# A change to a kernel

A Trainium2 kernel in raw Bass for eight cores. Each change is traced through the code before it is run; then its result is given, and at the end why.

## The inputs

From the reference program:

~~~python
kernel_name = 'mk_adj_resnorm_d1_adj_r2_9a4e15'
_drawn_inputs = setup_inputs
def setup_inputs(seed: int=0):
    np.random.seed(seed)
    _w = jnp.asarray
    def _rec_inputs():
        import jax
        import jax.numpy as jnp
        _gk = jax.random.key(seed)
        x = 7.22e-05 + 1 * jax.random.normal(jax.random.fold_in(_gk, 1), (128, 128, 512), jnp.float32)
        _a = jax.random.bernoulli(jax.random.fold_in(_gk, 2), 0.03125, (128, 128, 128))
        _a = jnp.logical_or(_a, jnp.eye(128, dtype=bool))
        adj = _a.astype(jnp.int32)
        return (x, adj)
    x, adj = _rec_inputs()
    def _L0_gnn_setup():
        import jax, jax.numpy as jnp
        import numpy as np
        import math
        D_MODEL = 512
        N_HEADS = 16
        D_HEAD = D_MODEL // N_HEADS
        B, S = (4, 1024)
        key = jax.random.key(seed)
        ks = jax.random.split(key, 10)
        x = jax.random.normal(ks[0], (B, S, D_MODEL), dtype=jnp.float32)
        mask = jax.random.randint(ks[1], (B, S, S), 0, 2, dtype=jnp.int32)
        eye = jnp.eye(S, dtype=jnp.int32)[None]
        mask = jnp.maximum(mask, eye)
        std = 1.0 / math.sqrt(D_MODEL)
        Wq = jax.random.normal(ks[2], (D_MODEL, D_MODEL), dtype=jnp.float32) * std
        Wk = jax.random.normal(ks[3], (D_MODEL, D_MODEL), dtype=jnp.float32) * std
        Wv = jax.random.normal(ks[4], (D_MODEL, D_MODEL), dtype=jnp.float32) * std
        Wo = jax.random.normal(ks[5], (D_MODEL, D_MODEL), dtype=jnp.float32) * std
        bq = jnp.zeros((D_MODEL,), dtype=jnp.float32)
        bk = jnp.zeros((D_MODEL,), dtype=jnp.float32)
        bv = jnp.zeros((D_MODEL,), dtype=jnp.float32)
        bo = jnp.zeros((D_MODEL,), dtype=jnp.float32)
        return {'x': x, 'mask': mask, 'Wq': Wq, 'bq': bq, 'Wk': Wk, 'bk': bk, 'Wv': Wv, 'bv': bv, 'Wo': Wo, 'bo': bo}
    _L0_gnn_all = _L0_gnn_setup()
    _L0_gnn_in = {k: v for k, v in _L0_gnn_all.items() if k in ('Wq', 'bq', 'Wk', 'bk', 'Wv', 'bv', 'Wo', 'bo')}
    del _L0_gnn_all
    return {'x': x, 'adj': adj, 'L0_gnn_Wq': _L0_gnn_in['Wq'], 'L0_gnn_bq': _L0_gnn_in['bq'], 'L0_gnn_Wk': _L0_gnn_in['Wk'], 'L0_gnn_bk': _L0_gnn_in['bk'], 'L0_gnn_Wv': _L0_gnn_in['Wv'], 'L0_gnn_bv': _L0_gnn_in['bv'], 'L0_gnn_Wo': _L0_gnn_in['Wo'], 'L0_gnn_bo': _L0_gnn_in['bo']}
def setup_inputs(seed=0):
    import zlib
    import numpy as np
    out = dict(_drawn_inputs(seed))
    spreads = {'L0_gnn_bq': (0.0, 0.1),
     'L0_gnn_bk': (0.0, 0.1),
     'L0_gnn_bv': (0.0, 0.1),
     'L0_gnn_bo': (0.0, 0.1)}
    factors = {}
    for name, (base, spread) in spreads.items():
        noise = np.random.default_rng([zlib.crc32(name.encode()), seed]).standard_normal(out[name].shape)
        drawn = base * np.exp(spread * noise) if base else spread * noise
        out[name] = jnp.asarray(drawn.astype(out[name].dtype))
    for name, factor in factors.items():
        out[name] = (out[name] * factor).astype(out[name].dtype)
    return out
~~~

## The kernel

This version passes the check below. Parts that the changes do not touch are left out, as marked.

~~~python
from contextlib import ExitStack
import concourse.bass as bass
import numpy as np
from concourse import mybir
ALU = mybir.AluOpType
ACT = mybir.ActivationFunctionType
F32 = mybir.dt.float32
F32R = mybir.dt.float32r
I32 = mybir.dt.int32
AX_X = mybir.AxisListType.X
NCORES = 8
P = 128
GB = 4
DH = 32
MASKED = -3.0e38
EPS = 1e-5
def gnn_attention(nc, xT, x, adj, Wk, Wq, Wv, Wo, bkqv, bo, out):
    NB, S, D = x.shape
    KC = D // P
    H = D // DH
    HC = H // KC
    TOK = GB * S
    NG = NB // GB
    SCALE = float(DH) ** -0.5
    assert S == P and KC == GB == HC == 4 and NB % GB == 0 and NG >= 2 and NG % 2 == 0
    NU = NG * KC
    K, Q, V, O = range(4)
    A, B = range(2)
    FIRST = ((K, 0), (Q, 0))
    ROW_SLOTS = 8
    V_SLOTS = 7
    OT_SLOTS = 6
    LAST = NU - 1
    BLK = 32
    FINAL = NB - GB
    ADDED = FINAL + 2
    SHIFTED = FINAL - 3
    WARM_UP = 9
    with ExitStack() as ctx:
        def sb(name, shape, dt=F32):
            return ctx.enter_context(nc.sbuf_tensor(name, shape, dt))
        def bank(name, shape):
            return ctx.enter_context(nc.psum_tensor(name, shape, F32))
        def sem(name):
            return ctx.enter_context(nc.semaphore(name))
        w_hi = [sb(f"w{w}_hi", [P, KC, D], F32R) for w in "kqvo"]
        w_lo = [sb(f"w{w}_lo", [P, KC, D], F32R) for w in "kqvo"]
        x_raw = sb("x_raw", [P, 2, TOK])
        w_raw = sb("w_raw", [P, D])
        xT_hi = [sb(f"xT_hi{i}", [P, KC, TOK], F32R) for i in range(2)]
        xT_lo = [sb(f"xT_lo{i}", [P, KC, TOK], F32R) for i in range(2)]
        k_all = sb("k_all", [P, 2, TOK])
        q_all = sb("q_all", [P, 2, TOK])
        v = sb("v", [P, V_SLOTS, D])
        probs = [sb(f"probs{i}", [P, H, S]) for i in range(2)]
        turned_probs = sb("turned_probs", [P, 2, P // BLK, GB // 2, HC, BLK])
        probsT = sb("probsT", [P, H, S])
        oT_hi = sb("oT_hi", [P, OT_SLOTS, TOK], F32R)
        oT_lo = sb("oT_lo", [P, OT_SLOTS, TOK], F32R)
        rows = sb("rows", [P, ROW_SLOTS, D])
        adj_in = sb("adj_in", [P, GB, S], I32)
        mask_add = sb("mask_add", [P, 2, GB, S])
        ident = sb("ident", [P, P])
        ident_r = sb("ident_r", [P, P], F32R)
        bias_cols = sb("bias_cols", [P, 3 * KC])
        scaled_bias = sb("scaled_bias", [P, KC])
        bo_all = sb("bo_all", [P, D])
        neg_max = sb("neg_max", [P, 2, H])
        exp_sum = sb("exp_sum", [P, 2, H])
        inv_sum = sb("inv_sum", [P, 2, H])
        moments = sb("moments", [P, GB, 6])
        mean_var = sb("mean_var", [P, GB, 2])
        var_eps = sb("var_eps", [P, GB])
        rstd = sb("rstd", [P, GB])
        shift = sb("shift", [P, GB])
        minus_half = sb("minus_half", [P, 2])
        eps = sb("eps", [P, 2])
        scores = bank("scores", [P, HC, GB * S])
        pT_bank = [bank(f"pT_bank{i}", [P, HC * S]) for i in range(2)]
        kq_bank = bank("kq_bank", [P, TOK])
        oy_bank = bank("oy_bank", [P, TOK])
        x_loaded = [[sem(f"x{i}_loaded{c}") for c in range(KC)] for i in range(2)]
        half_loaded = [[sem(f"first{n}_half_loaded{i}") for i in range(2)] for n in range(len(FIRST))]
        half_hi = [sem(f"first{n}_half_hi") for n in range(len(FIRST))]
        half_lo = [sem(f"first{n}_half_lo") for n in range(len(FIRST))]
        w_loaded = [[sem(f"w{w}_loaded{i}") for i in range(KC)] for w in "kqvo"]
        biases_loaded, bo_loaded = sem("biases_loaded"), sem("bo_loaded")
        adj_loaded = [sem(f"adj_loaded{i}") for i in range(GB)]
        rows_loaded = [sem(f"rows_loaded{i}") for i in range(ROW_SLOTS)]
        rows_stored = [sem(f"rows_stored{i}") for i in range(ROW_SLOTS)]
        cleared, ident_ready = sem("cleared"), sem("ident_ready")
        w_hi_ready = [sem(f"w{w}_hi_ready") for w in "kqvo"]
        w_lo_ready = [sem(f"w{w}_lo_ready") for w in "kqvo"]
        xT_hi_ready = sem("xT_hi_ready")
        xT_lo_first, xT_lo_ready = sem("xT_lo_first"), sem("xT_lo_ready")
        k_done, k_ready = sem("k_done"), sem("k_ready")
        q_done, q_ready = sem("q_done"), sem("q_ready")
        scores_done, masked, max_ready = sem("scores_done"), sem("masked"), sem("max_ready")
        exp_ready, inv_ready, probs_ready = sem("exp_ready"), sem("inv_ready"), sem("probs_ready")
        late_ready, pT_done, pT_ready = sem("late_ready"), sem("pT_done"), sem("pT_ready")
        turned, moved = sem("turned"), [sem(f"moved{i}") for i in range(2)]
        bias_ready = sem("bias_ready")
        mask_ready, v_done, v_ready = sem("mask_ready"), sem("v_done"), sem("v_ready")
        o_done, o_hi_ready, o_lo_ready = sem("o_done"), sem("o_hi_ready"), sem("o_lo_ready")
        y_done, bo_added, y_added = sem("y_done"), sem("bo_added"), sem("y_added")
        moments_ready, mean_ready = sem("moments_ready"), sem("mean_ready")
        var_ready, rstd_ready, normed = sem("var_ready"), sem("rstd_ready"), sem("normed")
        rows_hi_ready, rows_lo_ready = sem("rows_hi_ready"), sem("rows_lo_ready")
        shift_ready, final_normed = sem("shift_ready"), sem("final_normed")
        def w_staged(w, i):
            if w == V:
                return probs[1][:, HC * i:HC * (i + 1), :].rearrange("p h k -> p (h k)")
            if w < V and i < 2:
                return probs[0][:, HC * (2 * i + w):HC * (2 * i + w + 1), :].rearrange("p h k -> p (h k)")
            if w < V:
                return rows[:, GB, :] if (w, i) == (Q, 3) else v[:, GB + 2 * (i - 2) + w, :]
            return (rows[:, GB + 1, :], x_raw[:, 0, :], x_raw[:, 1, :], w_raw[:])[i]
        def half_block(i):
            return slice(i * D // 2, (i + 1) * D // 2)
        def bias(w, c):
            return bias_cols[:, KC * w + c:KC * w + c + 1]
        def x_staged(g, c):
            if g == 0:
                return probsT[:, HC * c:HC * (c + 1), :].rearrange("p h q -> p (h q)")
            return rows[:, c, :] if g == 1 else x_raw[:, c % 2, :]
        def v_batch(u, slot):
            r = u % KC
            if u < 2:
                b = 2 * u + slot
            elif u <= KC + 1:
                b = u + 2 if slot == A else NB
            elif r == 0:
                b = u + 1 + slot
            elif slot == A and r in (1, 3):
                b = u + 1 + (r == 1)
            else:
                return None
            return b if b < NB else None
        def o_batch(u, slot):
            r = u % KC
            if u > KC and ((r == 1 and slot == B) or r == 2 or (r == 3 and slot == B)):
                return u - 5 + (slot == B and r > 1)
            return None
        def filled_before(u, slot):
            for w in range(u - 1, -1, -1):
                if v_batch(w, slot) is not None:
                    return v_ready, v_batch(w, slot) + 1
                if o_batch(w, slot) is not None:
                    return y_added, o_batch(w, slot) + 1
            return None
        def o_batches(u):
            return [o_batch(u, slot) for slot in (A, B) if o_batch(u, slot) is not None]
        def o_bank(b, slot=None):
            if b < FINAL - 1:
                return pT_bank[slot][:]
            return (kq_bank[:], oy_bank[:])[b - FINAL + 1] if b <= FINAL else scores[:, b - FINAL - 1, :]
        def oT_cells(u):
            return oT_hi[:, u % OT_SLOTS, :], oT_lo[:, u % OT_SLOTS, :]
        def on_act(b):
            return b >= SHIFTED and (b < FINAL or b % 2 == 0)
        def final_count(b):
            if on_act(b):
                return final_normed, len([n for n in range(b + 1) if on_act(n)])
            return normed, len([n for n in range(b + 1) if not on_act(n)])
        def shift_count(b):
            return len([n for n in range(b + 1) if on_act(n)])
        def row_parts(b):
            return xT_hi[NG % 2][:, b - FINAL, :], xT_lo[NG % 2][:, b - FINAL, :]
        def ot_bank(u, half=None):
            if u == LAST and half == 0:
                return kq_bank[:]
            return oy_bank[:] if u < LAST - 1 else scores[:, HC - 1, :]
        def ot_cols(half):
            return slice(0, TOK) if half is None else slice(half * TOK // 2, (half + 1) * TOK // 2)
        def qk_bank(u, which):
            if which == Q and u == 0:
                return oy_bank
            if which == K and u == 1:
                return pT_bank[A]
            return pT_bank[B] if which == Q and 2 < u <= KC + 1 else kq_bank
        def row_slot(b):
            return b % ROW_SLOTS
        def row_uses(b):
            return b // ROW_SLOTS + 1
        def row_cells(b):
            return rows[:, row_slot(b), :]
        def heads(i):
            return slice(HC * i, HC * (i + 1))
        def upto(eng, semaphore, count):
            if count > 0:
                eng.wait_ge(semaphore, count)
        def splits_x(u):
            return [(g, c) for g in range(2, NG) for c in range(KC)
                    if u == (KC - 1 + min(c, 2) if g == 2 else KC * (g - 1) - 2 + c)]
        def by_blocks(u, i):
            return u < LAST or i < GB // 2
        def t_count(i):
            return i - GB // 2 + 1
        def probsT_blocks():
            return probsT[:].rearrange("p h q -> p (h q)").rearrange(
                "p (n a i j c) -> p n a i j c", n=2, a=P // BLK, i=GB // 2, j=HC)
        block = ctx.enter_context(nc.Block())
        @block.sync
        def _(sp):
            def load_x(g, c):
                if g == 2 and c < 2:
                    sp.wait_ge(w_lo_ready[O], c + 2)
                elif g >= 2:
                    sp.wait_ge(xT_lo_ready, KC * (g - 2) + c - 1)
                sp.dma_start(x_staged(g, c), xT[g, c]).then_inc(x_loaded[g % 2][c], 16)
            def move_blocks(u, half):
                sp.wait_ge(turned, GB * u + 2 * half + 2)
                if u == 0:
                    sp.wait_ge(xT_lo_first, KC)
                else:
                    sp.wait_ge(o_done, u)
                for a in range(P // BLK):
                    sp.dma_start(probsT_blocks()[:, half, a, :, :, :].rearrange("p i j c -> p (i j c)"),
                                 turned_probs[BLK * a:BLK * (a + 1), half, :, :, :, :].rearrange(
                                     "p b i j c -> p (b i j c)")).then_inc(moved[half], 16)
            def load_half(n, i):
                w, m = FIRST[n]
                sp.dma_start(w_staged(w, m)[:, half_block(i)], (Wk if w == K else Wq)[m, :, half_block(i)]
                             ).then_inc(half_loaded[n][i], 16)
            def load_weight(w, dram, i):
                sp.dma_start(w_staged(w, i), dram[i]).then_inc(w_loaded[w][i], 16)
            def load_adj(b):
                upto(sp, mask_ready, b - GB + 1)
                sp.dma_start(adj_in[:, b % GB, :], adj[b]).then_inc(adj_loaded[b % GB], 16)
            def load_rows(b):
                if b < GB:
                    sp.wait_ge(xT_lo_first, KC + b + 1)
                elif b < GB + 2:
                    sp.wait_ge(*((w_lo_ready[Q], KC) if b == GB else (w_lo_ready[O], 1)))
                upto(sp, rows_stored[row_slot(b)], 16 * (row_uses(b) - 1))
                sp.dma_start(row_cells(b), x[b]).then_inc(rows_loaded[row_slot(b)], 16)
            def store(b):
                sp.wait_ge(*final_count(b))
                sp.dma_start(out[b], row_cells(b)).then_inc(rows_stored[row_slot(b)], 16)
            load_half(0, 0)
# ... lines 241 to 287 left out
                    for b in range(FINAL, NB):
                        load_rows(b)
            store(FINAL - GB)
            move_blocks(LAST, 0)
            for b in range(FINAL - GB + 1, FINAL):
                store(b)
            for b in range(FINAL + 1, NB, 2):
                store(b)
            for slot in range(ROW_SLOTS):
                sp.wait_ge(rows_stored[slot], 16 * len(range(slot, NB, ROW_SLOTS)))
        @block.gpsimd
        def _(pool):
            def w_low(w, i):
                pool.wait_ge(w_hi_ready[w], i + 1)
                nc.gpsimd.tensor_tensor(w_lo[w][:, i, :], w_staged(w, i), w_hi[w][:, i, :].bitcast(F32),
                                        ALU.subtract).then_inc(w_lo_ready[w], 1)
            def xT_low(g, c):
                pool.wait_ge(xT_hi_ready, KC * g + c + 1)
                nc.gpsimd.tensor_tensor(xT_lo[g % 2][:, c, :], x_staged(g, c),
                                        xT_hi[g % 2][:, c, :].bitcast(F32),
                                        ALU.subtract).then_inc(xT_lo_ready, 1)
            def mask(b):
                g, i = divmod(b, GB)
                pool.wait_ge(adj_loaded[i], 16 * (g + 1))
                upto(pool, masked, KC * KC * (g - 1))
                nc.gpsimd.tensor_scalar(mask_add[:, g % 2, i, :].rearrange("p (b r) -> p b r", r=BLK),
                                        adj_in[:, i, :].rearrange("p (r b) -> p b r", r=BLK), 0.0, MASKED,
                                        ALU.is_equal, ALU.mult).then_inc(mask_ready, 1)
            def plain_mask(i):
                if i == GB // 2:
                    pool.wait_ge(masked, GB * (NU - KC))
                nc.gpsimd.tensor_scalar(mask_add[:, NG % 2, i, :], adj_in[:, i, :], 0.0, MASKED,
                                        ALU.is_equal, ALU.mult).then_inc(mask_ready, 1)
            def normalise(u, i):
                two = u % 2
                pool.wait_ge(inv_ready, GB * u + i + 1)
                nc.gpsimd.tensor_tensor(probs[two][:, heads(i), :], probs[two][:, heads(i), :],
                                        inv_sum[:, two, heads(i)].unsqueeze(2).broadcast_to([P, HC, S]),
                                        ALU.mult).then_inc(probs_ready, 1)
            def add_bo(b):
                if b == 0:
                    pool.wait_ge(bo_loaded, 16)
                pool.wait_ge(rows_loaded[row_slot(b)], 16 * row_uses(b))
                nc.gpsimd.tensor_tensor(row_cells(b), row_cells(b), bo_all[:],
                                        ALU.add).then_inc(bo_added, 1)
            def inverse_deviation(b):
                cell = slice(b % GB, b % GB + 1)
                pool.wait_ge(mean_ready, b + 1)
                nc.gpsimd.tensor_tensor(var_eps[:, cell], mean_var[:, b % GB, 1:2], eps[:, :1],
                                        ALU.add).then_inc(var_ready, 1)
                pool.wait_ge(var_ready, b + 1)
                nc.gpsimd.tensor_tensor(rstd[:, cell], var_eps[:, cell], minus_half[:, :1],
                                        ALU.pow).then_inc(rstd_ready, 1)
            def mean_shift(b):
                cell = slice(b % GB, b % GB + 1)
                pool.wait_ge(rstd_ready, b + 1)
                nc.gpsimd.tensor_scalar(shift[:, cell], mean_var[:, b % GB, 0:1], rstd[:, cell], -1.0,
                                        ALU.mult, ALU.mult).then_inc(shift_ready, 1)
            def rows_low(b):
                pool.wait_ge(rows_hi_ready, b - ADDED + 1)
                hi, lo = row_parts(b)
                nc.gpsimd.tensor_tensor(lo, row_cells(b), hi.bitcast(F32),
                                        ALU.subtract).then_inc(rows_lo_ready, 1)
            def final_scales(b):
                two = slice(b % GB, b % GB + 2)
                pool.wait_ge(mean_ready, b + 2)
                nc.gpsimd.tensor_tensor(var_eps[:, two], mean_var[:, two, 1], eps[:],
                                        ALU.add).then_inc(var_ready, 2)
                pool.wait_ge(var_ready, b + 2)
                pool.wait_ge(*final_count(FINAL - 3 if b == FINAL else FINAL - 1))
                nc.gpsimd.tensor_tensor(rstd[:, two], var_eps[:, two], minus_half[:],
                                        ALU.pow).then_inc(rstd_ready, 2)
                mean_shift(b)
            nc.gpsimd.memset(ident[:], 0.0).then_inc(cleared, 1)
            pool.wait_ge(cleared, 1)
            nc.gpsimd.affine_select(out=ident[:], in_=ident[:], compare_op=ALU.not_equal, fill=1.0, base=0,
                                    pattern=[[-1, P]], channel_multiplier=1).then_inc(ident_ready, 1)
            pool.wait_ge(ident_ready, 1)
            nc.gpsimd.tensor_copy(ident_r[:], ident[:]).then_inc(ident_ready, 1)
            nc.gpsimd.memset(minus_half[:], -0.5).then_inc(cleared, 1)
            nc.gpsimd.memset(eps[:], EPS).then_inc(cleared, 1)
            for b in range(GB):
                mask(b)
            pool.wait_ge(cleared, 3)
            for i in range(GB):
                normalise(0, i)
            for u in range(1, LAST):
                for g, c in splits_x(u - 1):
                    xT_low(g, c)
                if u == 1:
                    mask(GB)
                if u == 2:
                    w_low(O, 0)
                    w_low(O, 1)
                normalise(u, 0)
                if o_batch(u - 1, B) is not None:
                    inverse_deviation(o_batch(u - 1, B))
                normalise(u, 1)
                if u == 2:
                    w_low(O, 2)
                if o_batch(u, A) is not None:
                    inverse_deviation(o_batch(u, A))
                normalise(u, 2)
                if u == 2:
                    w_low(O, 3)
                normalise(u, 3)
                for b in o_batches(u + 1) if u < LAST - 1 else range(FINAL - 1, FINAL + 2):
                    add_bo(b)
                if u == 2:
                    mask(GB + 1)
                    mask(GB + 2)
                if u == 3:
                    mask(GB + 3)
                if u >= KC and u + 4 < NB:
                    mask(u + 4)
                if u == FINAL:
                    for i in range(GB // 2, GB):
                        plain_mask(i)
            normalise(LAST, 0)
            mean_shift(SHIFTED)
            normalise(LAST, 1)
            add_bo(FINAL + 2)
            add_bo(FINAL + 3)
            rows_low(FINAL + 2)
            rows_low(FINAL + 3)
            inverse_deviation(FINAL - 2)
            mean_shift(FINAL - 2)
            inverse_deviation(FINAL - 1)
            mean_shift(FINAL - 1)
            final_scales(FINAL)
            final_scales(FINAL + 2)
        @block.scalar
        def _(act):
            def w_high(w, i):
                act.wait_ge(w_loaded[w][i], 16)
                nc.scalar.activation(w_hi[w][:, i, :], w_staged(w, i), ACT.Copy).then_inc(w_hi_ready[w], 1)
            def half_high(n, i):
                w, m = FIRST[n]
                act.wait_ge(half_loaded[n][i], 16)
                nc.scalar.activation(w_hi[w][:, m, half_block(i)], w_staged(w, m)[:, half_block(i)],
                                     ACT.Copy).then_inc(w_hi_ready[w] if i else half_hi[n], 1)
            def xT_high(g, c):
                act.wait_ge(x_loaded[g % 2][c], 16 * (g // 2 + 1))
                upto(act, q_done, KC * (g - 1))
                nc.scalar.activation(xT_hi[g % 2][:, c, :], x_staged(g, c), ACT.Copy).then_inc(xT_hi_ready, 1)
            def k_out(u):
                c = u % KC
                act.wait_ge(k_done, u + 1)
                upto(act, scores_done, u - 1)
                cut = TOK if u < LAST else TOK // 2
                last = nc.scalar.activation(
                    k_all[:, u % 2, :cut].rearrange("p (i b r) -> p i b r", b=P // BLK, r=BLK),
                    qk_bank(u, K)[:, :cut].rearrange("p (i r b) -> p i b r", b=P // BLK, r=BLK),
                    ACT.Identity, bias=bias(K, c))
                if cut < TOK:
                    last = nc.scalar.activation(k_all[:, u % 2, cut:], kq_bank[:, cut:],
                                                ACT.Identity, bias=bias(K, c))
                last.then_inc(k_ready, 1)
            def q_out(u):
                c = u % KC
                act.wait_ge(q_done, u + 1)
                upto(act, scores_done, u - 1)
                nc.scalar.activation(q_all[:, u % 2, :], qk_bank(u, Q)[:], ACT.Identity,
                                     bias=scaled_bias[:, c:c + 1], scale=SCALE).then_inc(q_ready, 1)
            def v_out(b, slot):
                act.wait_ge(v_done, b + 1)
                upto(act, o_done, KC * ((b - V_SLOTS) // GB + 1))
                if b in (GB, GB + 2):
                    act.wait_ge(w_lo_ready[K], 3 + (b - GB) // 2)
                if b == GB + 1:
                    act.wait_ge(w_lo_ready[Q], 3)
                nc.scalar.activation(v[:, b % V_SLOTS, :], pT_bank[slot][:], ACT.Copy).then_inc(v_ready, 1)
            def evict_v(u, slot):
                if v_batch(u, slot) is not None:
                    v_out(v_batch(u, slot), slot)
            def exps(u, i):
                two = u % 2
                act.wait_ge(max_ready, GB * u + i + 1)
                for h in range(HC * i, HC * (i + 1)):
                    last = nc.scalar.activation(probs[two][:, h, :], probs[two][:, h, :], ACT.Exp,
                                                bias=neg_max[:, two, h:h + 1],
                                                accum_out=exp_sum[:, two, h:h + 1])
                last.then_inc(exp_ready, 1)
            def probsT_out(u, i):
                act.wait_ge(pT_done, t_count(i))
                act.wait_ge(o_done, u)
                nc.scalar.activation(probsT[:, heads(i), :].rearrange("p h q -> p (h q)"), pT_bank[i % 2][:],
                                     ACT.Copy).then_inc(pT_ready, 1)
            def oT_high(u, half=None):
                cols = ot_cols(half)
                act.wait_ge(o_done, u + 1 + (half or 0))
                upto(act, y_done, GB * ((u - OT_SLOTS) // KC + 1))
                nc.scalar.activation(oT_cells(u)[0][:, cols], ot_bank(u, half)[:, cols], ACT.Identity,
                                     bias=bias(V, u % KC)).then_inc(o_hi_ready, 1)
            def rows_high(b):
                act.wait_ge(bo_added, b + 1)
                act.wait_ge(q_done, FINAL)
                nc.scalar.activation(row_parts(b)[0], row_cells(b), ACT.Copy).then_inc(rows_hi_ready, 1)
            def final_result(b):
                cell = slice(b % GB, b % GB + 1)
                upto(act, rows_lo_ready, b - ADDED + 1)
                act.wait_ge(shift_ready, shift_count(b))
                nc.scalar.activation(row_cells(b), o_bank(b) if b >= ADDED else row_cells(b), ACT.Identity, bias=shift[:, cell],
                                     scale=rstd[:, cell]).then_inc(final_normed, 1)
            half_high(0, 0)
            xT_high(0, 0)
# ... lines 494 to 555 left out
            exps(LAST, 3)
            final_result(SHIFTED)
            rows_high(FINAL + 2)
            rows_high(FINAL + 3)
# ... lines 560 to 565 left out
            for b in range(FINAL, NB, 2):
                final_result(b)
                act.wait_ge(*final_count(b))
                nc.scalar.dma_start(out[b], row_cells(b)).then_inc(rows_stored[row_slot(b)], 16)
        @block.vector
        def _(dve):
            def w_low(w, i):
                dve.wait_ge(w_hi_ready[w], i + 1)
                nc.vector.tensor_tensor(w_lo[w][:, i, :], w_staged(w, i), w_hi[w][:, i, :].bitcast(F32),
                                        ALU.subtract).then_inc(w_lo_ready[w], 1)
            def half_low(n, i):
                w, m = FIRST[n]
                dve.wait_ge(*((w_hi_ready[w], m + 1) if i else (half_hi[n], 1)))
                nc.vector.tensor_tensor(w_lo[w][:, m, half_block(i)], w_staged(w, m)[:, half_block(i)],
                                        w_hi[w][:, m, half_block(i)].bitcast(F32),
                                        ALU.subtract).then_inc(w_lo_ready[w] if i else half_lo[n], 1)
            def xT_low(g, c):
                dve.wait_ge(xT_hi_ready, KC * g + c + 1)
                nc.vector.tensor_tensor(xT_lo[g % 2][:, c, :], x_staged(g, c),
                                        xT_hi[g % 2][:, c, :].bitcast(F32),
                                        ALU.subtract).then_inc(xT_lo_first, 1)
            def masked_scores(u, i):
                g = u // KC + (not by_blocks(u, i))
                if u % KC == 0 or not by_blocks(u, i):
                    dve.wait_ge(mask_ready, GB * (u // KC) + i + 1 + (0 if by_blocks(u, i) else GB // 2))
                dve.wait_ge(scores_done, u + 1)
                if (u, i) == (0, 0):
                    dve.wait_ge(w_lo_ready[K], 2)
                    dve.wait_ge(w_lo_ready[Q], 2)
                if (u, i) == (1, 0):
                    dve.wait_ge(w_lo_ready[V], KC)
                upto(dve, turned, GB * (u - 2) + i + 1)
                nc.vector.tensor_tensor(probs[u % 2][:, heads(i), :],
                                        scores[:, :, i * S:(i + 1) * S],
                                        mask_add[:, g % 2, i, :].unsqueeze(1).broadcast_to([P, HC, S]),
                                        ALU.add).then_inc(masked, 1)
            def maxima(u, i):
                two = u % 2
                dve.wait_ge(masked, GB * u + i + 1)
                nc.vector.tensor_reduce(neg_max[:, two, heads(i)], probs[two][:, heads(i), :], axis=AX_X,
                                        op=ALU.max, negate=True).then_inc(max_ready, 1)
            def masked_maxima(u, i):
                masked_scores(u, i)
                masked_scores(u, i + 1)
                maxima(u, i)
                maxima(u, i + 1)
            def inverse_sums(u, i):
                two = u % 2
                dve.wait_ge(exp_ready, GB * u + i + 1)
                nc.vector.reciprocal(inv_sum[:, two, heads(i)], exp_sum[:, two, heads(i)]).then_inc(inv_ready, 1)
            def turn(u, i):
                half = i // 2
                dve.wait_ge(probs_ready, GB * u + i + 1)
                upto(dve, moved[half], 64 * u)
                nc.vector.transpose(turned_probs[:, half, :, i % 2, :, :].rearrange("p b j c -> p j b c"),
                                    probs[u % 2][:, heads(i), :].rearrange("p j (b c) -> p j b c", c=BLK)
                                    ).then_inc(turned, 1)
            def normalise(u, i):
                two = u % 2
                inverse_sums(u, i)
                dve.wait_ge(inv_ready, GB * u + i + 1)
                nc.vector.tensor_tensor(probs[two][:, heads(i), :], probs[two][:, heads(i), :],
                                        inv_sum[:, two, heads(i)].unsqueeze(2).broadcast_to([P, HC, S]),
                                        ALU.mult).then_inc(late_ready, 1)
            def oT_low(u, half=None):
                cols = ot_cols(half)
                dve.wait_ge(o_hi_ready, u + 1 + (half or 0))
                hi, lo = oT_cells(u)
                nc.vector.scalar_tensor_tensor(lo[:, cols], ot_bank(u, half)[:, cols], bias(V, u % KC),
                                               hi[:, cols].bitcast(F32), ALU.add,
                                               ALU.subtract).then_inc(o_lo_ready, 1)
            def residual(b, slot=None):
                dve.wait_ge(y_done, b + 1)
                dve.wait_ge(bo_added, b + 1)
                nc.vector.tensor_tensor(row_cells(b), o_bank(b, slot), row_cells(b),
                                        ALU.add).then_inc(y_added, 1)
            def moments_of(b):
                if b < ADDED:
                    dve.wait_ge(y_added, b + 1)
                    nc.vector.bn_stats(moments[:, b % GB, :], row_cells(b)).then_inc(moments_ready, 1)
                else:
                    dve.wait_ge(y_done, b + 1)
                    nc.vector.bn_stats(moments[:, b % GB, :], o_bank(b)).then_inc(moments_ready, 1)
            def mean_and_variance(b):
                dve.wait_ge(moments_ready, b + 1)
                if b > FINAL:
                    dve.wait_ge(shift_ready, b - FINAL)
                nc.vector.bn_aggr(mean_var[:, b % GB, :], moments[:, b % GB, :]).then_inc(mean_ready, 1)
            def result(b):
                cell = b % GB
                dve.wait_ge(rstd_ready, b + 1)
                nc.vector.tensor_scalar(row_cells(b), row_cells(b) if b < ADDED else o_bank(b), mean_var[:, cell, 0:1],
                                        rstd[:, cell:cell + 1], ALU.subtract, ALU.mult).then_inc(normed, 1)
            def residual_of(u, slot):
                if o_batch(u, slot) is not None:
                    residual(o_batch(u, slot), slot)
            def statistics_of(u, slot):
                if o_batch(u, slot) is not None:
                    moments_of(o_batch(u, slot))
                    mean_and_variance(o_batch(u, slot))
            def result_of(u, slot):
                if o_batch(u, slot) is not None:
                    result(o_batch(u, slot))
            half_low(0, 0)
            xT_low(0, 0)
            half_low(1, 0)
            xT_low(0, 1)
            half_low(0, 1)
            xT_low(0, 2)
            half_low(1, 1)
            xT_low(0, 3)
            w_low(K, 1)
            w_low(Q, 1)
            dve.wait_ge(biases_loaded, 16)
            nc.vector.tensor_scalar(scaled_bias[:], bias_cols[:, KC:2 * KC], SCALE, None,
                                    ALU.mult).then_inc(bias_ready, 1)
            for i in range(KC):
                w_low(V, i)
            for i in range(GB):
                masked_scores(0, i)
                maxima(0, i)
            w_low(K, 2)
            inverse_sums(0, 0)
            inverse_sums(0, 1)
            w_low(Q, 2)
            masked_scores(1, 0)
            maxima(1, 0)
            turn(0, 0)
            inverse_sums(0, 2)
            w_low(K, 3)
            turn(0, 1)
            inverse_sums(0, 3)
            turn(0, 2)
            masked_scores(1, 1)
            maxima(1, 1)
            turn(0, 3)
            masked_scores(1, 2)
            maxima(1, 2)
            w_low(Q, 3)
            inverse_sums(1, 0)
            masked_scores(1, 3)
            maxima(1, 3)
            xT_low(1, 0)
            xT_low(1, 1)
            inverse_sums(1, 1)
            turn(1, 0)
            xT_low(1, 2)
            inverse_sums(1, 2)
            turn(1, 1)
            xT_low(1, 3)
            inverse_sums(1, 3)
            turn(1, 2)
            for u in range(2, LAST):
                if u > KC + 1:
                    oT_low(u - 2)
                masked_scores(u, 0)
                maxima(u, 0)
                masked_scores(u, 1)
                maxima(u, 1)
                turn(u - 1, 3)
                statistics_of(u - 1, B)
                masked_scores(u, 2)
                maxima(u, 2)
                inverse_sums(u, 0)
                masked_scores(u, 3)
                maxima(u, 3)
                residual_of(u, A)
                statistics_of(u, A)
                if u <= KC + 1:
                    oT_low(u - 2)
                inverse_sums(u, 1)
                turn(u, 0)
                result_of(u - 1, B)
                inverse_sums(u, 2)
                turn(u, 1)
                if u < LAST - 1:
                    residual_of(u, B)
                    inverse_sums(u, 3)
                    result_of(u, A)
                    turn(u, 2)
            inverse_sums(LAST - 1, 3)
            turn(LAST - 1, 2)
            residual_of(LAST - 1, B)
            turn(LAST - 1, 3)
            masked_scores(LAST, 0)
            maxima(LAST, 0)
            masked_scores(LAST, 1)
            oT_low(LAST - 2)
            maxima(LAST, 1)
            inverse_sums(LAST, 0)
            masked_scores(LAST, 2)
            masked_scores(LAST, 3)
            maxima(LAST, 2)
            inverse_sums(LAST, 1)
            maxima(LAST, 3)
            turn(LAST, 0)
            turn(LAST, 1)
            oT_low(LAST - 1)
            normalise(LAST, 2)
            normalise(LAST, 3)
            residual(FINAL - 1)
            statistics_of(LAST - 1, B)
            moments_of(FINAL - 1)
            mean_and_variance(FINAL - 1)
            oT_low(LAST, 0)
            oT_low(LAST, 1)
            for b in range(FINAL, NB):
                if b < ADDED:
                    residual(b)
                moments_of(b)
                mean_and_variance(b)
            result(FINAL + 1)
            result(FINAL + 3)
        @block.tensor
        def _(pe):
            def three_passes(dst, left, right, ready=None, chunks=range(KC)):
                for c in chunks:
                    if ready is not None:
                        ready(c)
                    for a, b in ((0, 0), (0, 1), (1, 0)):
                        last = nc.tensor.matmul(dst, left[a](c), right[b](c), start=(c == 0 and a == b),
                                                stop=(c == KC - 1 and a == 1))
                return last
            def x_ready(g, c):
                if g < 2:
                    pe.wait_ge(xT_lo_first, KC * g + c + 1)
                else:
                    pe.wait_ge(xT_lo_ready, KC * (g - 2) + c + 1)
            def high_product(n, c):
                w, m = FIRST[n]
                pe.wait_ge(*((half_hi[n], 1) if c < KC // 2 else (w_hi_ready[w], m + 1)))
                pe.wait_ge(xT_hi_ready, c + 1)
                nc.tensor.matmul(qk_bank(m, w)[:], w_hi[w][:, m, P * c:P * (c + 1)], xT_hi[0][:, c, :],
                                 start=(c == 0), stop=False)
            def low_products(n, c):
                w, m = FIRST[n]
                pe.wait_ge(*((half_lo[n], 1) if c < KC // 2 else (w_lo_ready[w], m + 1)))
                pe.wait_ge(xT_lo_first, c + 1)
                nc.tensor.matmul(qk_bank(m, w)[:], w_hi[w][:, m, P * c:P * (c + 1)], xT_lo[0][:, c, :],
                                 start=False, stop=False)
                last = nc.tensor.matmul(qk_bank(m, w)[:], w_lo[w][:, m, P * c:P * (c + 1)], xT_hi[0][:, c, :],
                                        start=False, stop=(c == KC - 1))
                if c == KC - 1:
                    last.then_inc((k_done, q_done)[w], 1)
            def project(u, which, done):
                g, m = divmod(u, KC)
                def ready(c):
                    if u < KC:
                        pe.wait_ge(w_lo_ready[which], m + 1)
                    x_ready(g, c)
                three_passes(qk_bank(u, which)[:],
                             [lambda c: w_hi[which][:, m, P * c:P * (c + 1)],
                              lambda c: w_lo[which][:, m, P * c:P * (c + 1)]],
                             [lambda c: xT_hi[g % 2][:, c, :], lambda c: xT_lo[g % 2][:, c, :]],
                             ready if m == 0 or g == 0 else None).then_inc(done, 1)
            def k_of(u):
                if u > 0 and qk_bank(u - 1, Q) is kq_bank:
                    pe.wait_ge(q_ready, u)
                elif u > 0:
                    pe.wait_ge(k_ready, u)
                project(u, K, k_done)
            def q_of(u):
                if qk_bank(u, Q) is kq_bank:
                    pe.wait_ge(k_ready, u + 1 if u > 1 else 1)
                elif u > 0:
                    pe.wait_ge(v_ready, KC)
                    pe.wait_ge(q_ready, u)
                project(u, Q, q_done)
            def v_of(b, slot):
                g, cols = b // GB, slice(b % GB * S, (b % GB + 1) * S)
                def ready(c):
                    if b == 0:
                        pe.wait_ge(w_lo_ready[V], c + 1)
                    x_ready(g, c)
                three_passes(pT_bank[slot][:],
                             [lambda c: xT_hi[g % 2][:, c, cols], lambda c: xT_lo[g % 2][:, c, cols]],
                             [lambda c: w_hi[V][:, c, :], lambda c: w_lo[V][:, c, :]],
                             ready if b % GB == 0 else None).then_inc(v_done, 1)
            def scores_of(u):
                pe.wait_ge(k_ready, u + 1)
                pe.wait_ge(q_ready, u + 1)
                upto(pe, masked, GB * u)
                for i in range(GB):
                    cols = slice(i * S, (i + 1) * S)
                    for j in range(HC):
                        head = slice(DH * j, DH * (j + 1))
                        last = nc.tensor.matmul(scores[:, j, cols], q_all[head, u % 2, cols], k_all[head, u % 2, cols],
                                                start=True, stop=True, tile_position=(DH * j, 0))
                last.then_inc(scores_done, 1)
            def probs_transposed(u, i):
                pe.wait_ge(late_ready, t_count(i))
                pe.wait_ge(*filled_before(LAST, i % 2))
                for j in range(HC):
                    last = nc.tensor.transpose(pT_bank[i % 2][:, j * S:(j + 1) * S],
                                               probs[u % 2][:, HC * i + j, :], ident[:])
                last.then_inc(pT_done, 1)
# ... lines 862 to 886 left out
            def output_projection(b, slot=None, chunks=range(KC)):
                g, cols = b // GB, slice(b % GB * S, (b % GB + 1) * S)
                def ready(c):
                    if b == 0:
                        pe.wait_ge(w_lo_ready[O], c + 1)
                    pe.wait_ge(o_lo_ready, KC * g + c + 1 + (b >= NB - GB // 2 and c == KC - 1))
# ... lines 893 to 899 left out
            def fill(u, slot):
                if filled_before(u, slot) is not None:
                    pe.wait_ge(*filled_before(u, slot))
                if (u, slot) == (0, A):
                    pe.wait_ge(k_ready, 2)
                if (u, slot) == (KC + 1, B):
                    pe.wait_ge(q_ready, KC + 2)
                if v_batch(u, slot) is not None:
                    v_of(v_batch(u, slot), slot)
                if o_batch(u, slot) is not None:
                    output_projection(o_batch(u, slot), slot)
            def keep_clock(count):
                for _ in range(count):
                    nc.tensor.matmul(scores[:, 0, :P], ident[:], ident[:], start=True, stop=True)
            def add_rows(b):
                pe.wait_ge(ident_ready, 2)
                pe.wait_ge(rows_lo_ready, b - ADDED + 1)
                for part in row_parts(b):
                    nc.tensor.matmul(o_bank(b), ident_r[:], part, start=False, stop=False)
# ... lines 919 to 981 left out
def kernel(x, adj, L0_gnn_Wq, L0_gnn_bq, L0_gnn_Wk, L0_gnn_bk, L0_gnn_Wv, L0_gnn_bv, L0_gnn_Wo, L0_gnn_bo):
# ... lines 983 to 985 left out
    NB, S, D = x.shape
    per_core, KC = NB // NCORES, D // P
    def column_blocks(w):
        return np.asarray(w).reshape(KC, P, KC, P).transpose(2, 1, 0, 3).reshape(KC, P, D)
    def row_chunks(w):
        return np.asarray(w).reshape(KC, P, D)
    def columns(b):
        return np.asarray(b).reshape(KC, P).T
# ... lines 994 to 1000 left out
    for core in range(NCORES):
        own = slice(core * per_core, (core + 1) * per_core)
        xT = x[own].reshape(per_core // GB, GB * S, KC, P).transpose(0, 2, 3, 1)
        arrays = {"xT": xT, "x": x[own], "adj": adj[own], **shared}
        maps.append({name: np.ascontiguousarray(a) for name, a in arrays.items()})
    nc = bacc.Bacc("TRN2", target_bir_lowering=False, num_devices=1)
    args = [nc.dram_tensor(name, a.shape, mybir.dt.from_np(a.dtype), kind="ExternalInput").ap()
            for name, a in maps[0].items()]
    args.append(nc.dram_tensor("result", (per_core, S, D), F32, kind="ExternalOutput").ap())
# ... lines 1010 to 1013 left out
~~~

## The check

Each version is built for the chip and then run in the instruction-level simulator with its race detector on. The run must end, and the outputs must be finite and agree with the reference within bounds. A version can fail by a data race, a semaphore race, a deadlock, NaN or inf, wrong values, a read of memory that it has not written, or a refusal by the build. The simulator fills memory that was never written with NaN and refuses most reads of bytes that still belong to an earlier tile.

## Change 1, to the kernel above

~~~diff
--- before.py
+++ after.py
@@ -348,16 +348,12 @@
                 hi, lo = row_parts(b)
                 nc.gpsimd.tensor_tensor(lo, row_cells(b), hi.bitcast(F32),
                                         ALU.subtract).then_inc(rows_lo_ready, 1)
-            def final_scales(b):
+            def last_deviations(b):
                 two = slice(b % GB, b % GB + 2)
-                pool.wait_ge(mean_ready, b + 2)
-                nc.gpsimd.tensor_tensor(var_eps[:, two], mean_var[:, two, 1], eps[:],
-                                        ALU.add).then_inc(var_ready, 2)
+                pool.wait_ge(*final_count(FINAL - 1))
                 pool.wait_ge(var_ready, b + 2)
-                pool.wait_ge(*final_count(FINAL - 3 if b == FINAL else FINAL - 1))
                 nc.gpsimd.tensor_tensor(rstd[:, two], var_eps[:, two], minus_half[:],
                                         ALU.pow).then_inc(rstd_ready, 2)
-                mean_shift(b)
             nc.gpsimd.memset(ident[:], 0.0).then_inc(cleared, 1)
             pool.wait_ge(cleared, 1)
             nc.gpsimd.affine_select(out=ident[:], in_=ident[:], compare_op=ALU.not_equal, fill=1.0, base=0,
@@ -414,8 +410,11 @@
             mean_shift(FINAL - 2)
             inverse_deviation(FINAL - 1)
             mean_shift(FINAL - 1)
-            final_scales(FINAL)
-            final_scales(FINAL + 2)
+            inverse_deviation(FINAL)
+            mean_shift(FINAL)
+            pool.wait_ge(*final_count(SHIFTED))
+            inverse_deviation(FINAL + 1)
+            last_deviations(FINAL + 2)
         @block.scalar
         def _(act):
             def w_high(w, i):
@@ -651,6 +650,18 @@
                 if b > FINAL:
                     dve.wait_ge(shift_ready, b - FINAL)
                 nc.vector.bn_aggr(mean_var[:, b % GB, :], moments[:, b % GB, :]).then_inc(mean_ready, 1)
+            def last_variances(b):
+                two = slice(b % GB, b % GB + 2)
+                dve.wait_ge(mean_ready, b + 2)
+                dve.wait_ge(rstd_ready, FINAL)
+                nc.vector.tensor_scalar(var_eps[:, two], mean_var[:, two, 1], EPS, None,
+                                        ALU.add).then_inc(var_ready, 2)
+            def last_shift(b):
+                cell = slice(b % GB, b % GB + 1)
+                dve.wait_ge(shift_ready, shift_count(FINAL))
+                dve.wait_ge(rstd_ready, b + 2)
+                nc.vector.tensor_scalar(shift[:, cell], mean_var[:, b % GB, 0:1], rstd[:, cell], -1.0,
+                                        ALU.mult, ALU.mult).then_inc(shift_ready, 1)
             def result(b):
                 cell = b % GB
                 dve.wait_ge(rstd_ready, b + 1)
@@ -774,7 +785,9 @@
                     residual(b)
                 moments_of(b)
                 mean_and_variance(b)
+            last_variances(FINAL + 2)
             result(FINAL + 1)
+            last_shift(FINAL + 2)
             result(FINAL + 3)
         @block.tensor
         def _(pe):
~~~

### Trace

1. The diff, hunk by hunk.
 - Pool: `final_scales` becomes `last_deviations`. The two-cell add into `var_eps`, the `mean_ready` wait and the `mean_shift` call go. The `pow` into `rstd[:, two]` stays, after waits on `final_count(FINAL - 1)` and `var_ready`.
 - Pool tail: `inverse_deviation(FINAL)`, `mean_shift(FINAL)`, a wait on `final_count(SHIFTED)`, `inverse_deviation(FINAL + 1)` and `last_deviations(FINAL + 2)`. It touches `var_eps`, `rstd`, `shift`, `var_ready`, `rstd_ready` and `shift_ready`.
 - Vector: new `last_variances` (writes `var_eps`, adds 2 to `var_ready`) and `last_shift` (writes `shift`, adds 1 to `shift_ready`).
 - Vector tail: `last_variances(FINAL + 2)` precedes `result(FINAL + 1)`, and `last_shift(FINAL + 2)` follows it.

2. Constants. 128 batches over 8 cores give NB = 16. NG = 4, NU = 16, LAST = 15, FINAL = 12, ADDED = 14 and SHIFTED = 9. `on_act` holds for 9, 10, 11, 12 and 14. So `final_count(9)` is `final_normed` 1, `final_count(11)` is 3, `shift_count(12)` is 4 and `shift_count(14)` is 5. Cells are b % 4: batch 12 has cell 0, 13 has 1, 14 has 2 and 15 has 3.

3. Does the earlier write of `rstd` cell 0 overtake a reader? Its last reader is `result(8)` on Vector, issued in the u = 14 trip by `result_of(u - 1, B)`. Pool waits `mean_ready` 13, incremented by a Vector instruction queued much later. The Trainium skill's PSUM page describes the VectorE queue as strict FIFO, and Vector's own waits for y_done and moments_ready lie between. Cell 1 was last read by `final_result(9)` on Scalar; `pool.wait_ge(*final_count(SHIFTED))` covers that. Cells 2 and 3 were read by `final_result(10)` and `final_result(11)`, and `final_normed` 3 covers both.

4. Are the values of `mean_var` kept until read? `mean_and_variance(13)` waits `shift_ready` 1 (batch 9, cell 1), 14 waits 2 (batch 10, cell 2), and 15 waits 3 (batch 11, cell 3). Each old cell has been read by its `mean_shift`. The new Vector reads of cells 2 and 3 wait for `mean_ready` 16, which counts all sixteen aggregations.

5. Does `last_variances(14)` overwrite `var_eps` cells 2 and 3 too early? Their readers are the Pool `pow` instructions of batches 10 and 11, which raise `rstd_ready` to 11 and 12. The line `dve.wait_ge(rstd_ready, FINAL)` waits for 12, so the memory is free. The `[P, 2]` operands in SBUF and the immediate EPS raise no evident legality problem.

6. `shift` and its semaphore. `last_shift(14)` writes cell 2 after `shift_ready` 4 and `rstd_ready` 16. The count 4 includes all four Pool shifts, so the Vector increment to 5 cannot stand in for a Pool one. The old reader of cell 2, `final_result(10)`, finished before Pool's last `pow`, through `final_normed` 3. Scalar's wait for 5 in `final_result(14)` is met only by `last_shift`. This semaphore is ordered.

7. Now `var_ready`, which has increments from two engines for the first time. After `inverse_deviation(11)` it stands at 12. Remaining Pool lines:
 - batch 12: wait `mean_ready` 13, add with `.then_inc(var_ready, 1)`, then `pool.wait_ge(var_ready, b + 1)`, that is 13;
 - batch 13: wait `final_normed` 1 and `mean_ready` 14, add with +1, then wait 14;
 - `last_deviations(14)`: wait 16.
 
 Vector adds 2 in `last_variances`. Can this +2 land while Pool still needs 13 or 14 to mean its own adds?

8. Vector's gates before that +2 are `mean_ready` 16 and `rstd_ready` 12. Reaching `mean_ready` 16 takes `y_done` 16 and `shift_ready` 1, 2 and 3. `shift_ready` 3 is `mean_shift(11)`. So the latest Pool event behind Vector in these gates is `mean_shift(11)`, which comes before `inverse_deviation(12)`. `rstd_ready` 12 is earlier still. Nothing printed makes Vector wait for Pool's batch 12 or 13 `var_ready` increment.

9. Does the tensor engine supply the order through `y_done`? Batches 13, 14 and 15 go to `scores` banks 0, 1 and 2, and 12 to `oy_bank`. None waits on a deviation by the printed helpers; `add_rows` waits `rows_lo_ready`, which Pool raises before `inverse_deviation(FINAL - 2)`. Part of `output_projection` and the final calls are left out. The passing code's own order did not need such an edge: there Pool's deviations followed `mean_ready` 14 and 16, and waiting the other way from `y_done` 16 on batch 12's `var_ready` would have been circular. In that code Pool added batches 12 and 13 only after `mean_ready` 14 and had no rival incrementer.

10. A schedule that shows it: Pool is delayed after `mean_shift(11)`, while Vector runs through batches 12 to 15. Vector then raises `var_ready` from 12 to 14. Pool issues the batch 12 add, and its wait for 13 is already met by Vector's increment. The `pow` may read `var_eps` cell 0 before the add has landed. Likewise 12 + 1 + 2 = 15 satisfies the wait for 14 before batch 13's add. The milder schedule, with the Pool at batch 13, has the same defect. The Trainium skill's GPSIMD page describes the completion semaphore as the thing that gates a dependent Pool instruction, so this wait carries the order.

11. Other counts. `rstd_ready` is raised by Pool alone: 13, 14, then +2 to 16. `result(13)` waits 14 and reads cell 1; `result(15)` waits 16. Is there a deadlock? Vector issues `last_variances` before `result(13)`; Pool's wait for 16 needs that +2, which needs only `rstd_ready` 12. `last_shift` needs `rstd_ready` 16, which Pool delivers without needing `last_shift`. `final_result(12)` needs `shift_ready` 4 from Pool. No cycle appears.

12. Weighing. Memory reuse, `shift_ready`, `rstd_ready` and progress all close. The one open place is `var_ready`: the waits for 13 and 14 on Pool can be met by Vector's +2, because `last_variances` waits for `rstd_ready` 12 and not 14. On common timing the values may come out right, but the increments are unordered with those waits, which a race detector can report whatever the timing. The resulting unordered read of `var_eps` is secondary to it. The forecast is a semaphore race.

Verdict before the run: it fails with a semaphore race (chance of passing: 7 in 100).

### Result

The version failed with a semaphore race.

~~~text
SemaphoreRace: DVE (I-2151) increments semaphore 195:var_ready from 14 to 16 and is not ordered after Pool (I-673)'s wait for it >= 13, which can be met by Pool (I-671) (incremented it to 13) and also by this update: on hardware the wait may pass after either.
~~~

## Trying a fix

Step 8 found this fault: DVE I-2151 is the +2 of `last_variances`, Pool I-671 batch 12's add, and I-673 its wait for 13. `dve.wait_ge(rstd_ready, FINAL)` is too low; 14 puts the +2 after both single-batch waits, 13 and 14.

~~~diff
--- before.py
+++ after.py
@@ -654,5 +654,5 @@
                 two = slice(b % GB, b % GB + 2)
                 dve.wait_ge(mean_ready, b + 2)
-                dve.wait_ge(rstd_ready, FINAL)
+                dve.wait_ge(rstd_ready, FINAL + 2)
                 nc.vector.tensor_scalar(var_eps[:, two], mean_var[:, two, 1], EPS, None,
                                         ALU.add).then_inc(var_ready, 2)
~~~

Only Pool raises `rstd_ready`, and it reaches 14 after batch 13's `pow`, issued behind Pool's waits for `var_ready` 13 and 14. Batch 13 needs `mean_ready` 14 and `final_normed` 1, neither of which needs `last_variances`, so no cycle appears. Vector's `shift_ready` increment already follows the four counted Pool shifts. The remaining risk is a second fault in the left-out lines or in the two-cell operands, and it looks small. Chance of passing: 93 in 100.

The patched version passed the check.

The run confirms that gating the +2 at `rstd_ready` 14 ends the race and brings no deadlock; the patched version was not run on a chip. The patch cures the fault. It gives up the overlap of the two-cell add with Pool's deviations of batches 12 and 13. Vector's next line, `result(FINAL + 1)`, waits for the same 14 anyway. No other printed place needs mending.

## Why change 1 failed

The rule: an increment that a wait does not count is safe when it is ordered after the wait, or after the increments that the wait counted. The message shows an increment ordered after neither. Before the change, Pool alone raised `var_ready`, so its queue order held that rule.

On a chip the `pow` could issue before its add completes. Both operands start at partition 0, so each Q7 core reads the 16 partitions it wrote itself. The Trainium skill's GPSIMD page describes the stale read for a different core's partitions, so harm is not settled (not run).

The trace in hindsight. The forecast was right by the right cause; steps 7 and 8 decided it.

Step 9 is false in an aside: it says that waiting from `y_done` 16 on batch 12's `var_ready` "would have been circular". In the passing code `final_scales(FINAL)` waits for `mean_ready` 14, which by the printed waits needs `y_done` 14, not 16, so no circle follows.

Step 11 says that the +2 "needs only `rstd_ready` 12". `last_variances` also waits for `mean_ready` 16, as step 8 has it; that closes no cycle either.

Steps 8 and 9 partly rest on left-out tensor lines; the message settles that no unseen line gave an order.

To carry over. When part of a counted chain moves to another engine, check for every remaining wait on that semaphore whether an increment that it does not count, the moved one or a later one, can land before that wait; it is safe if its gates put it after that wait or after the increments that the wait counts, or if the moved increment has its own semaphore.
